# A change to a kernel

A Trainium2 kernel in raw Bass. Each change is traced through the code before it is run; then its result is given, and at the end why.

## The inputs

From the reference program:

~~~python
kernel_name = 'mk_gnn_ffn_d1_gnn_r64_27c195'
_drawn_inputs = setup_inputs
def setup_inputs(seed: int=0):
    np.random.seed(seed)
    _w = jnp.asarray
    def _rec_inputs():
        import jax
        import jax.numpy as jnp
        _gk = jax.random.key(seed)
        x = -0.0003713 + 1 * jax.random.normal(jax.random.fold_in(_gk, 1), (50000, 256), jnp.float32)
        src = jax.random.randint(jax.random.fold_in(_gk, 2), (25000,), 0, 50000, jnp.int32)
        dst = jax.random.randint(jax.random.fold_in(_gk, 3), (25000,), 0, 50000, jnp.int32)
        _o = jnp.argsort(dst, stable=True)
        src = src[_o]
        dst = dst[_o]
        edge_weight = 0.00107675 + 0.999702 * jax.random.normal(jax.random.fold_in(_gk, 12), (25000,), jnp.float32)
        return (x, src, dst, edge_weight)
    x, src, dst, edge_weight = _rec_inputs()
    def _L0_gnn_setup():
        import jax, jax.numpy as jnp
        import numpy as np
        N = 50000
        NNZ = 12500
        D = 256
        key = jax.random.key(seed)
        k1, k2, k3, k4 = jax.random.split(key, 4)
        m = jax.random.normal(k1, (N, D), dtype=jnp.float32)
        row = jnp.sort(jax.random.randint(k2, (NNZ,), 0, N))
        col = jax.random.randint(k3, (NNZ,), 0, N)
        vals = jax.random.normal(k4, (NNZ,), dtype=jnp.float32)
        return {'m': m, 'row': row, 'col': col, 'vals': vals}
    _L0_gnn_all = _L0_gnn_setup()
    _L0_gnn_in = {k: v for k, v in _L0_gnn_all.items() if k in ()}
    del _L0_gnn_all
    def _L0_ffn_setup():
        import math
        import jax, jax.numpy as jnp
        import numpy as np
        CAPACITY_FACTOR = 1.25
        key = jax.random.key(seed)
        ks = jax.random.split(key, 5)
        B, L, D, F, E = (8, 128, 256, 1024, 8)
        h = jax.random.normal(ks[0], (B, L, D), dtype=jnp.float32)
        gate_w = jax.random.normal(ks[1], (D, E), dtype=jnp.float32) * 0.02
        gate_b = jnp.zeros((E,), dtype=jnp.float32)
        w1 = jax.random.normal(ks[2], (E, D, F), dtype=jnp.float32) * (1.0 / math.sqrt(D))
        b1 = jnp.zeros((E, F), dtype=jnp.float32)
        w2 = jax.random.normal(ks[3], (E, F, D), dtype=jnp.float32) * (1.0 / math.sqrt(F))
        b2 = jnp.zeros((E, D), dtype=jnp.float32)
        return {'h': h, 'gate_w': gate_w, 'gate_b': gate_b, 'w1': w1, 'b1': b1, 'w2': w2, 'b2': b2}
    _L0_ffn_all = _L0_ffn_setup()
    _L0_ffn_in = {k: v for k, v in _L0_ffn_all.items() if k in ('gate_w', 'gate_b', 'w1', 'b1', 'w2', 'b2')}
    del _L0_ffn_all
    return {'x': x, 'src': src, 'dst': dst, 'edge_weight': edge_weight, 'L0_ffn_gate_w': _L0_ffn_in['gate_w'], 'L0_ffn_gate_b': _L0_ffn_in['gate_b'], 'L0_ffn_w1': _L0_ffn_in['w1'], 'L0_ffn_b1': _L0_ffn_in['b1'], 'L0_ffn_w2': _L0_ffn_in['w2'], 'L0_ffn_b2': _L0_ffn_in['b2']}
def setup_inputs(seed=0):
    import zlib
    import numpy as np
    out = dict(_drawn_inputs(seed))
    spreads = {'L0_ffn_gate_b': (0.0, 0.1), 'L0_ffn_b1': (0.0, 0.742), 'L0_ffn_b2': (0.0, 0.524)}
    factors = {}
    for name, (base, spread) in spreads.items():
        noise = np.random.default_rng([zlib.crc32(name.encode()), seed]).standard_normal(out[name].shape)
        drawn = base * np.exp(spread * noise) if base else spread * noise
        out[name] = jnp.asarray(drawn.astype(out[name].dtype))
    for name, factor in factors.items():
        out[name] = (out[name] * factor).astype(out[name].dtype)
    return out
~~~

## The kernel

This version passes the check below. Parts that the changes do not touch are left out, as marked.

~~~python
import math
from contextlib import ExitStack
import concourse.bass as bass
from concourse import mybir
ALU = mybir.AluOpType
ACT = mybir.ActivationFunctionType
AX = mybir.AxisListType
F32 = mybir.dt.float32
F32R = mybir.dt.float32r
F16 = mybir.dt.float16
I32 = mybir.dt.int32
U8 = mybir.dt.uint8
P = 128
G = 8
STEP = G * P
# ... lines 16 to 22 stand in the diff
        self.base, self.n = base, 0
    def inc(self):
        self.n += 1
        return 1
    def now(self):
        return self.base + self.n
HOLD = 6
INPUTS = 3
# ... lines 31 to 38 left out
def edge_and_constants(nc, ctx, t):
    x, src, dst, weight = t["x"], t["src"], t["dst"], t["weight"]
    agg = t["agg"]
    N, D = x.shape
# ... lines 43 to 49 left out
    def sb(name, shape, dt):
        return ctx.enter_context(nc.sbuf_tensor(name, shape, dt))
    def sem(name):
        return ctx.enter_context(nc.semaphore(name))
# ... lines 54 to 64 left out
    stats = sb("e_stats", [P, G, 6], F32)
    mv = sb("e_mv", [P, 2, G, 2], F32)
    std = sb("e_std", [P, 2, G], F32)
# ... lines 68 to 74 left out
    shift = sb("shift", [P, G], F32)
    target = sb("target", [P, HOLD, G], I32)
    ones, before, ident, eps = t["ones"], t["before"], t["ident"], t["eps"]
    ps_sum = ctx.enter_context(nc.psum_tensor("ps_sum", [P, G, D], F32))
    ps_cnt = ctx.enter_context(nc.psum_tensor("ps_cnt", [P, 512], F32))
    weights_loaded = sem("weights_loaded")
    set_up = sem("set_up")
    pool_set = sem("pool_set")
    agg_zeroed = sem("agg_zeroed")
    idx_loaded = [sem(f"idx_loaded{r}") for r in range(INPUTS)]
    gathered = [sem(f"gathered{r}") for r in range(INPUTS)]
# ... lines 86 to 96 left out
    step = sem("e_step")
# ... lines 98 to 105 left out
    with nc.Block() as block:
        @block.sync
        def _(sp):
            def load(i, r):
                s, h = HOLD * i + r, r % INPUTS
                if not (isinstance(i, int) and s < INPUTS):
                    sp.wait_ge(edge_done, s + 1 - INPUTS)
                b = base_of(i, r)
                sp.dma_start(dst_col[:, h, :], row_view(dst[bass.ds(b, STEP)])).then_inc(idx_loaded[h], 16)
                sp.dma_start(src_col[:, h, :], row_view(src[bass.ds(b, STEP)])).then_inc(idx_loaded[h], 16)
                sp.dma_start(w_col[:, h, :], row_view(weight[bass.ds(b, STEP)])).then_inc(idx_loaded[h], 16)
                sp.dma_start(src_row[:, h, :], src[bass.ds(b, STEP)].partition_broadcast(P))\
                    .then_inc(idx_loaded[h], 16)
            steps(sp, S, HOLD, load)
            w1, w2, raw = t["w1"], t["w2"], t["raw"]
            WF = raw.shape[1] // 2
# ... lines 122 to 127 left out
        def _(pool):
# ... lines 129 to 132 left out
            pool.affine_select(out=before[:], in_=before[:], compare_op=ALU.is_gt, fill=0.0, base=0,
                               pattern=[[1, P]], channel_multiplier=-1).then_inc(pool_set, 1)
            pool.affine_select(out=ident[:], in_=ident[:], compare_op=ALU.not_equal, fill=1.0, base=0,
                               pattern=[[-1, P]], channel_multiplier=1).then_inc(pool_set, 1)
            def gather(i, r):
                s, h = HOLD * i + r, r % INPUTS
                pool.wait_ge(idx_loaded[h], 64 * (turn(i, r) + 1))
                pool.nop(nofuse=True)
                if not (isinstance(i, int) and s < INPUTS):
                    pool.wait_ge(edge_done, s + 1 - INPUTS)
                    pool.nop(nofuse=True)
                for c in range(G):
                    pool.indirect_dma_start(
                        out=rows[:, h, c, :], out_offset=None, in_=x[:, :],
                        in_offset=bass.IndirectOffsetOnAxis(ap=dst_col[:, h, c:c + 1], axis=0),
                    ).then_inc(gathered[h], 16)
# ... lines 149 to 218 left out
        def _(v):
# ... lines 220 to 226 left out
            def masks(h, q, chunks):
                for c in chunks:
                    last = v.tensor_scalar(same[:, h, c, :], src_row[:, q, :], srcf[:, h, c:c + 1], None,
                                           ALU.is_equal)
                return last
            def body(i, r):
# ... lines 233 to 238 left out
                for c in range(G):
                    last = v.bn_stats(stats[:, c, :], rows[:, q, c, :])
# ... lines 241 to 243 left out
                for c in range(G):
                    last = v.bn_aggr(mv[:, h, c, :], stats[:, c, :])
# ... lines 246 to 264 left out
                for c in range(G):
                    last = v.tensor_tensor(earlier[:, h, c, :],
# ... lines 267 to 270 left out
                for c in range(G):
                    last = v.tensor_scalar(msg[:, h, c, :], norm16[:, h, c, :], w32[:, h, c:c + 1], None, ALU.mult)
# ... lines 273 to 283 left out
        def _(pe):
            def body(i, r):
# ... lines 286 to 290 left out
                for c in range(G):
                    for b in range(c):
                        pe.matmul(ps_cnt[:, c:c + 1], seen(b, c), ones[:, 0:1], start=(b == 0), stop=False)
                    last = pe.matmul(ps_cnt[:, c:c + 1], earlier[:, h, c, :], ones[:, 0:1],
# ... lines 295 to 297 left out
                for k in range(BANKS):
                    if not (isinstance(i, int) and s == 0):
                        pe.wait_ge(sums_out, BANKS * (s - 1) + k + 1)
                    for c in range(k * PER_BANK, (k + 1) * PER_BANK):
                        for b in range(G):
                            last = pe.matmul(ps_sum[:, c, :], seen(b, c), msg[:, h, b, :],
# ... lines 304 to 306 left out
def route_tokens(nc, ctx, t):
    x, agg, slots, out = t["x"], t["agg"], t["slots"], t["out"]
    gate_w, gate_b = t["gate_w"], t["gate_b"]
    N, D = x.shape
    E = gate_w.shape[1]
    KD = D // P
    W = slots.shape[1]
    C, QUEUE = t["C"], t["QUEUE"]
    S = -(-N // STEP)
    LAST = S - 1
    REPEATED = S * STEP - N
    assert LAST % RING == 0
    def base_of(i, r):
        s = RING * i + r
        return N - STEP if (isinstance(i, int) and s == LAST) else i * (RING * STEP) + r * STEP
    def sb(name, shape, dt):
        return ctx.enter_context(nc.sbuf_tensor(name, shape, dt))
    def sem(name):
# ... lines 325 to 331 stand in the diff
    gb = sb("gb", [P, E], F32)
    stats = sb("t_stats", [P, G, 6], F32)
    mv = sb("t_mv", [P, 2, G, 2], F32)
    std = sb("t_std", [P, 2, G], F32)
    shift = sb("t_shift", [P, 2, G], F32)
    token_i = sb("token_i", [P, G], I32)
    token = sb("token", [P, G], F32)
    expert_i = sb("expert_i", [P, E], I32)
    expert = sb("expert", [P, E], F32)
# ... lines 341 to 346 stand in the diff
    best = sb("best", [P, G], F32)
    hot = sb("hot", [P, 2, G, E], F16)
    place = sb("place", [P, 2, G + 1, E], F32)
    kept_hot = sb("kept_hot", [P, G, E], F32)
    own = sb("own", [P, G, E], F32)
    kept = sb("kept", [P, G], F32)
    where = sb("where", [P, G], F32)
    slot_i = sb("slot_i", [P, RING, G], I32)
    ones, before, ident, eps = t["ones"], t["before"], t["ident"], t["eps"]
    ps_T = ctx.enter_context(nc.psum_tensor("ps_T", [P, G * KD, P], F32))
    ps_L = ctx.enter_context(nc.psum_tensor("ps_L", [P, 512], F32))
    ps_R = ctx.enter_context(nc.psum_tensor("ps_R", [P, 512], F32))
    logits = ps_L[:, 0:G * E].rearrange("p (g e) -> p g e", g=G)
    ranks = ps_R[:, 0:(G + 1) * E].rearrange("p (g e) -> p g e", g=G + 1)
    bound_i = sb("bound_i", [1, E, t["UMAX"]], I32)
# ... lines 362 to 367 left out
    first_unit, first_row, first_blank = t["first_unit"], t["first_row"], t["first_blank"]
    consts = sem("t_consts")
    split = sem("t_split")
    pool_set = sem("t_pool_set")
    loaded = [sem(f"t_loaded{r}") for r in range(2)]
    x1_ready = sem("x1_ready")
# ... lines 374 to 385 left out
    step = sem("t_step")
# ... lines 387 to 389 left out
    with nc.Block() as block:
        @block.sync
        def _(sp):
            sp.dma_start(gw[:], gate_w.rearrange("(k p) e -> p k e", p=P)).then_inc(consts, 16)
            sp.dma_start(gb[:], gate_b.partition_broadcast(P)).then_inc(consts, 16)
            def load(i, r):
                s = RING * i + r
# ... lines 397 to 409 stand in the diff
                load(0, r)
                store(0, r - 1, base_of(0, r - 1))
            with sp.Fori(1, S // RING) as i:
                for r in range(RING):
                    load(i, r)
# ... lines 415 to 419 left out
            load(n, 0)
            store(n - 1, RING - 1, base_of(n - 1, RING - 1))
            sp.wait_ge(out_written[RING - 1], 16 * n)
            store(n, 0, base_of(n, 0))
            for r in range(RING):
# ... lines 425 to 445 stand in the diff
                pool.wait_ge(sent[r], 16 * G * (S // RING + (r < S % RING)))
        @block.scalar
        def _(act):
            def body(i, r):
# ... lines 450 to 452 left out
                act.activation(std[:, q, :], mv[:, q, :, 1], ACT.Sqrt, bias=eps[:, 0:1]).then_inc(std_ready, 1)
                act.wait_ge(norm_ready, s + 1)
                if not (isinstance(i, int) and s < 2):
                    act.wait_ge(turned, BANKS * (s - 1))
                act.nop(nofuse=True)
                def copy(k):
                    if k == 0 and not (isinstance(i, int) and s < 1):
                        act.wait_ge(gated, s)
                    act.wait_ge(turned, BANKS * s + k + 1)
                    part = slice(k * PER_BANK, (k + 1) * PER_BANK)
# ... lines 463 to 470 stand in the diff
                copy(BANKS - 1)
            steps(act, S, RING, body)
        @block.tensor
        def _(pe):
            def rank(i, r):
                s = RING * i + r
                q = r % 2
# ... lines 478 to 487 stand in the diff
                pe.wait_ge(hT_ready, BANKS * s + k + 1)
                if not (isinstance(i, int) and isinstance(s, int) and s < 1):
                    pe.wait_ge(hot_ready, s)
                else:
                    pe.wait_ge(consts, 32)
                for g in range(k * G // BANKS, (k + 1) * G // BANKS):
                    for kd in range(KD):
                        last = pe.matmul(logits[:, g, :], hT[:, g * KD + kd, :], gw[:, kd, :],
                                         start=(kd == 0), stop=(kd == KD - 1))
                if k == BANKS - 1:
                    last.then_inc(gated, 1)
            def body(i, r):
                s = RING * i + r
                q = r % 2
                for k in range(BANKS):
                    pe.wait_ge(h_ready, BANKS * s + k + 1)
                    if not (isinstance(i, int) and s < 1):
                        pe.wait_ge(hT_ready, BANKS * (s - 1) + k + 1)
                    for n in range(k * PER_BANK, (k + 1) * PER_BANK):
                        g, kd = divmod(n, KD)
                        last = pe.transpose(ps_T[:, n, :], h[:, q, g, kd * P:(kd + 1) * P], ident[:])
                    last.then_inc(turned, 1)
                    if k == 1 and not (isinstance(i, int) and s < 1):
                        rank(*((i, r - 1) if r else (i - 1, RING - 1)))
                    if k:
                        gate(s, k - 1, i)
                gate(s, BANKS - 1, i)
            steps(pe, S, RING, body)
# ... lines 516 to 526 stand in the diff
            v.tensor_scalar(prefer[:], expert[:], -1.0, float(E), ALU.mult, ALU.add)
            v.tensor_scalar(limit[:], expert[:], float(QUEUE), float(C), ALU.mult, ALU.add)
            v.tensor_scalar(place[:, 1, G, :], expert[:], float(QUEUE), None, ALU.mult).then_inc(step, 1)
            v.wait_ge(step, 2)
# ... lines 531 to 534 left out
            def statistics(i, r, n):
                s = RING * i + r
                q = r % 2
                last_step = isinstance(i, int) and s == LAST
                v.wait_ge(loaded[q], 32 * ((RING // 2) * i + r // 2 + 1))
# ... lines 540 to 551 stand in the diff
                else:
                    v.engine_nop().then_inc(step, n.inc())
                v.wait_ge(step, n.now())
                v.nop(nofuse=True)
                for g in range(G):
                    last = v.bn_aggr(mv[:, q, g, :], stats[:, g, :])
                last.then_inc(stats_ready, 1)
# ... lines 559 to 573 stand in the diff
                s = RING * i + r
                q = r % 2
                last_step = isinstance(i, int) and s == LAST
                v.wait_ge(gated, s + 1)
                v.tensor_tensor(lg[:], logits, gb[:].unsqueeze(1).broadcast_to([P, G, E]), ALU.add)\
                    .then_inc(step_b, n.inc())
# ... lines 580 to 586 stand in the diff
                v.scalar_tensor_tensor(out=cand[:], in0=less, scalar=0.0,
                                       in1=prefer[:].unsqueeze(1).broadcast_to([P, G, E]),
                                       op0=ALU.is_equal, op1=ALU.mult).then_inc(step_b, n.inc())
                v.wait_ge(step_b, n.now())
                v.tensor_reduce(best[:], cand[:], AX.X, ALU.max).then_inc(step_b, n.inc())
                v.wait_ge(step_b, n.now())
                if last_step:
                    v.tensor_tensor(own[:], cand[:], best[:].unsqueeze(2).broadcast_to([P, G, E]), ALU.is_equal)\
                        .then_inc(step_b, n.inc())
                    v.wait_ge(step_b, n.now())
                    v.tensor_tensor(hot[:, q], own[:], fresh[:].unsqueeze(2).broadcast_to([P, G, E]), ALU.mult)\
                        .then_inc(hot_ready, 1)
                else:
                    v.tensor_tensor(hot[:, q], cand[:], best[:].unsqueeze(2).broadcast_to([P, G, E]), ALU.is_equal)\
                        .then_inc(hot_ready, 1)
                    v.engine_nop().then_inc(step_b, n.inc())
            def slot(i, r, n):
# ... lines 604 to 614 left out
                v.tensor_tensor(kept_hot[:], kept_hot[:], hot[:, q], ALU.mult).then_inc(step_b, n.inc())
                v.tensor_reduce(where[:], own[:], AX.X, ALU.add).then_inc(step_b, n.inc())
                v.wait_ge(step_b, n.now())
                v.tensor_reduce(kept[:], kept_hot[:], AX.X, ALU.add).then_inc(step_b, n.inc())
                v.wait_ge(step_b, n.now())
                v.scalar_tensor_tensor(out=where[:], in0=kept[:], scalar=-FLAG, in1=where[:],
                                       op0=ALU.mult, op1=ALU.add).then_inc(step_b, n.inc())
                v.wait_ge(step_b, n.now())
                v.tensor_scalar(slot_i[:, r, :], where[:], FLAG, None, ALU.add).then_inc(slot_ready, 1)
                assert n.n == PER_B - CHOICE, n.n
            def body(i, r):
# ... lines 626 to 628 left out
                scales(i, r, a)
                if not (isinstance(i, int) and s == 0):
                    choice(*steps_before(i, r, 1), Count((s - 1) * PER_B))
            steps(v, S, RING, body)
            n = LAST // RING
# ... lines 634 to 639 stand in the diff
            v.wait_ge(step, n.now())
            v.scalar_tensor_tensor(out=queued[:], in0=expert[0:1, :], scalar=-float(QUEUE), in1=filled[:],
                                   op0=ALU.mult, op1=ALU.add).then_inc(step, n.inc())
            v.wait_ge(step, n.now())
            v.tensor_tensor(over[:], queued[:].unsqueeze(2).broadcast_to([1, E, t["UMAX"]]), bound_i[:], ALU.is_gt)\
                .then_inc(step, n.inc())
            v.wait_ge(step, n.now())
            v.tensor_reduce(count[:], over[:], AX.X, ALU.add).then_inc(step, n.inc())
            v.memset(begin[:], 0.0).then_inc(step, n.inc())
            v.wait_ge(step, n.now())
            for e in range(E):
                v.scalar_tensor_tensor(out=begin[:, e + 1:e + 2], in0=count[:, e:e + 1], scalar=1.0,
                                       in1=begin[:, e:e + 1], op0=ALU.max, op1=ALU.add).then_inc(step, n.inc())
                v.wait_ge(step, n.now())
            v.tensor_scalar(offset[:], expert[0:1, :], float(QUEUE), None, ALU.mult).then_inc(step, n.inc())
            v.wait_ge(step, n.now())
            v.scalar_tensor_tensor(out=offset[:], in0=begin[:, 0:E], scalar=-float(t["UNIT"]), in1=offset[:],
                                   op0=ALU.mult, op1=ALU.add).then_inc(step, n.inc())
            v.wait_ge(step, n.now())
# ... lines 659 to 664 stand in the diff
    first_unit, first_row, first_blank = t["first_unit"], t["first_row"], t["first_blank"]
    E, D, F = w1.shape
    N = out.shape[0]
    W = slots.shape[1]
    QUEUE, UNIT, UMAX = t["QUEUE"], t["UNIT"], t["UMAX"]
    KD, KF = D // P, F // P
    SUB = UNIT // P
    WF = KD * F
    assert KF * D == WF and E >= 6 and E % 2 == 0
    HUGE = 1e4
    def sb(name, shape, dt):
        return ctx.enter_context(nc.sbuf_tensor(name, shape, dt))
    def sem(name):
        return ctx.enter_context(nc.semaphore(name))
    raw, whi, wlo = t["raw"], t["whi"], t["wlo"]
    b1r = sb("b1r", [E * KF, P], F32)
    b1c = sb("b1c", [P, E * KF], F32)
# ... lines 682 to 690 stand in the diff
    xlo = sb("xlo", [P, KD, UNIT], F32R)
    hm = sb("hm", [P, KF, UNIT], F32)
    hhi = sb("hhi", [P, KF, UNIT], F32R)
    hlo = sb("hlo", [P, KF, UNIT], F32R)
    ex = sb("ex", [P, SUB, E], F32)
    total = sb("total", [P, SUB], F32)
    prob = sb("prob", [P, SUB], F32)
    y = sb("y", [P, SUB, D], F32)
    low = sb("low", [P, SUB, D], F32)
    finite = sb("finite", [P, SUB, D], U8)
    yo = sb("yo", [P, SUB, D], F32)
    ident = t["ident"]
    ps_T = ctx.enter_context(nc.psum_tensor("u_T", [P, KD, UNIT], F32))
    ps_H = ctx.enter_context(nc.psum_tensor("u_H", [P, 2, UNIT], F32))
    ps_Y = ctx.enter_context(nc.psum_tensor("u_Y", [P, SUB, 512], F32))
    b1_loaded = sem("b1_loaded")
# ... lines 707 to 719 stand in the diff
    ex_ready = sem("ex_ready")
    prob_ready = sem("prob_ready")
    turned = sem("u_turned")
# ... lines 723 to 725 left out
    relu_done = sem("relu_done")
    hhi_ready = sem("hhi_ready")
    hid_ready = sem("hid_ready")
# ... lines 729 to 737 stand in the diff
    def experts(eng, body):
        def one(e, buf):
            begin = eng.value_load(first_unit[0:1, bass.ds(e, 1)], min_val=0, max_val=(E - 1) * UMAX)
            end = eng.value_load(first_unit[0:1, bass.ds(e + 1, 1)], min_val=1, max_val=E * UMAX)
# ... lines 742 to 748 left out
    with nc.Block() as block:
        @block.sync
        def _(sp):
# ... lines 752 to 764 stand in the diff
                if not (isinstance(e, int) and e == E - 1):
# ... lines 766 to 784 stand in the diff
                pool.dma_start(raw[:, 0:WF].rearrange("p (k f) -> p k f", k=KD),
                               w1[bass.ds(e, 1)].rearrange("o (k p) f -> (o p) k f", p=P)).then_inc(raw_loaded, 16)
                pool.dma_start(raw[:, WF:2 * WF].rearrange("p (k d) -> p k d", k=KF),
                               w2[bass.ds(e, 1)].rearrange("o (k p) d -> (o p) k d", p=P)).then_inc(raw_loaded, 16)
            def split_weights(e, buf):
                pool.wait_ge(raw_loaded, 32 * e)
                pool.nop(nofuse=True)
                pool.tensor_copy(whi[:, buf, :], raw[:]).then_inc(split, 1)
                pool.wait_ge(split, 2 * e + 1)
                pool.tensor_tensor(wlo[:, buf, :], raw[:], whi[:, buf, :].bitcast(F32), ALU.subtract)\
# ... lines 795 to 802 stand in the diff
                    split_weights(e + 1, 1 - buf)
                if not (isinstance(e, int) and e >= E - 2):
                    pool.wait_ge(split, 2 * (e + 2))
# ... lines 806 to 811 stand in the diff
                        pool.indirect_dma_start(
                            out=out[:, :], out_offset=bass.IndirectOffsetOnAxis(ap=token[:, s:s + 1], axis=0),
                            in_=yo[:, s, :], in_offset=None, bounds_check=N - 1, oob_is_err=False,
                        ).then_inc(y_sent, 16)
                    pool.wait_ge(y_sent, 16 * SUB * (u + 1))
# ... lines 817 to 825 stand in the diff
            def expert(e, buf, begin, end):
                act.activation(b1e[:], b1c[:, bass.ds(e * KF, KF)], ACT.Copy).then_inc(b1_own, 1)
# ... lines 828 to 837 stand in the diff
                        act.activation(hm[:, f, :], ps_H[:, f % 2, :], ACT.Relu, bias=b1e[:, f:f + 1])\
                            .then_inc(relu_done, 1)
                        act.wait_ge(relu_done, KF * u + (f + 1 + SEED["relu_done"]))
# ... lines 841 to 846 stand in the diff
        def _(v):
            v.memset(blank[:], 0.0).then_inc(blank_set, 1)
# ... lines 849 to 868 stand in the diff
                v.tensor_tensor(xlo[:], ps_T[:], xhi[:].bitcast(F32), ALU.subtract).then_inc(x_ready, 1)
            def expert(e, buf, begin, end):
                v.tensor_copy(b2e[:], b2b[:, bass.ds(e, 1), :].rearrange("p o d -> p (o d)")).then_inc(b2_own, 1)
                v.wait_ge(b2_own, e + 1)
                v.nop(nofuse=True)
                with v.Fori(begin, end) as u:
                    c = Count(u * PER)
                    normalise(u + 1)
                    for f in range(KF):
                        v.wait_ge(hhi_ready, KF * u + (f + 1))
                        v.tensor_tensor(hlo[:, f, :], hm[:, f, :], hhi[:, f, :].bitcast(F32), ALU.subtract)\
                            .then_inc(hid_ready, 1)
                    v.wait_ge(ex_ready, u + 1)
                    v.tensor_reduce(total[:], ex[:], AX.X, ALU.add).then_inc(step, c.inc())
                    lower(u + 1)
                    v.wait_ge(step, c.now())
                    v.reciprocal(prob[:], total[:]).then_inc(prob_ready, 1)
                    v.wait_ge(second_done, u + 1)
                    for s in range(SUB):
                        last = v.tensor_tensor(y[:, s, :], ps_Y[:, s, 0:D], b2e[:], ALU.add)
                    last.then_inc(y_read, 1)
                    v.wait_ge(prob_ready, u + 1 + SEED["prob_ready"])
                    v.wait_ge(y_read, u + 1 + SEED["y_read"])
                    for s in range(SUB):
                        last = v.tensor_scalar(y[:, s, :], y[:, s, :], prob[:, s:s + 1], None, ALU.mult)
                    last.then_inc(step, c.inc())
                    v.wait_ge(step, c.now())
# ... lines 896 to 902 stand in the diff
                    v.wait_ge(step, c.now())
# ... lines 904 to 910 stand in the diff
            v.wait_ge(b2_loaded, 16)
            experts(v, expert)
        @block.tensor
        def _(pe):
            pe.wait_ge(b1_loaded, 16)
# ... lines 916 to 922 stand in the diff
                    for k in range(KD):
                        last = pe.transpose(ps_T[:, k, s * P:(s + 1) * P], hn[:, s, k * P:(k + 1) * P], ident[:])
                last.then_inc(turned, 1)
            transposes(0)
            def expert(e, buf, begin, end):
                pe.wait_ge(split, 2 * (e + 1))
                pe.nop(nofuse=True)
                with pe.Fori(begin, end) as u:
                    pe.wait_ge(x_ready, u + 1)
                    for f in range(KF):
                        pe.wait_ge(relu_done, KF * u + (f - 1 + SEED["relu_done"]))
                        passes = [(w, a, k) for k in range(KD) for w, a in ((whi, xhi), (whi, xlo), (wlo, xhi))]
                        for j, (w, a, k) in enumerate(passes):
                            last = pe.matmul(ps_H[:, f % 2, :], w1_at(w, buf, k, f), a[:, k, :],
                                             start=(j == 0), stop=(j == len(passes) - 1))
                        last.then_inc(first_done, 1)
                    transposes(u + 1)
                    pe.wait_ge(y_read, u + SEED["y_read"])
                    for f in range(KF):
                        pe.wait_ge(hid_ready, KF * u + (f + 1 + SEED["hid_ready"]))
                        for s in range(SUB):
                            cols = slice(s * P, (s + 1) * P)
                            for j, (a, w) in enumerate(((hhi, whi), (hhi, wlo), (hlo, whi))):
                                last = pe.matmul(ps_Y[:, s, 0:D], a[:, f, cols], w2_at(w, buf, f),
                                                 start=(f == 0 and j == 0), stop=(f == KF - 1 and j == 2))
                    last.then_inc(second_done, 1)
            experts(pe, expert)
def build_program(nc, x, src, dst, edge_weight, gate_w, gate_b, w1, b1, w2, b2, out):
    N, D = x.shape
    E = gate_w.shape[1]
    C = max(1, math.ceil(CAPACITY_FACTOR * N / E))
# ... lines 954 to 960 stand in the diff
    t["agg"] = nc.dram_tensor("agg", (AGG, D), F16, kind="Internal").ap()
    t["slots"] = nc.dram_tensor("slots", (E * QUEUE, W), F32, kind="Internal").ap()
    with ExitStack() as outer:
        t["ident"] = outer.enter_context(nc.sbuf_tensor("ident", [P, P], F32))
        t["before"] = outer.enter_context(nc.sbuf_tensor("before", [P, P], F16))
        t["ones"] = outer.enter_context(nc.sbuf_tensor("ones", [P, P], F16))
        t["eps"] = outer.enter_context(nc.sbuf_tensor("eps", [P, 1], F32))
        for name, n in (("first_unit", E + 1), ("first_row", E), ("first_blank", E)):
            t[name] = outer.enter_context(nc.sbuf_tensor(name, [1, n], I32))
        WF = w1.shape[1] * w1.shape[2] // P
        t["raw"] = outer.enter_context(nc.sbuf_tensor("raw", [P, 2 * WF], F32))
        with ExitStack() as ctx:
            edge_and_constants(nc, ctx, t)
        t["whi"] = outer.enter_context(nc.sbuf_tensor("whi", [P, 2, 2 * WF], F32R))
        t["wlo"] = outer.enter_context(nc.sbuf_tensor("wlo", [P, 2, 2 * WF], F32R))
# ... lines 976 to 995 left out
~~~

## The check

Each version is built for the chip and then run in the instruction-level simulator with its race detector on. The run must end, and the outputs must be finite and agree with the reference within bounds. A version can fail by a data race, a semaphore race, a deadlock, NaN or inf, wrong values, a read of memory that it has not written, or a refusal by the build. The simulator fills memory that was never written with NaN and refuses most reads of bytes that still belong to an earlier tile.

## Change 1, to the kernel above

~~~diff
--- before.py
+++ after.py
@@ -16,7 +16,7 @@
 EPS = 1e-5
 CAPACITY_FACTOR = 1.25
 FLAG = float(1 << 20)
-MEAN, RSTD, TOKEN, LOGIT = 256, 257, 258, 259
+MEAN, RSTD, TOKEN, LOGIT = 0, 1, 2, 3
 RING = 4
 class Count:
     def __init__(self, base):
@@ -325,7 +325,8 @@
         return ctx.enter_context(nc.semaphore(name))
     xt = sb("xt", [P, 2, G, D], F32)
     at = sb("at", [P, 2, G, D], F16)
-    pay = sb("pay", [P, RING, G, W], F32)
+    x1 = sb("x1", [P, RING, G, D], F32)
+    rec = sb("rec", [P, RING, G, W], F32)
     h = sb("h", [P, 2, G, D], F32)
     hT = sb("hT", [P, G * KD, P], F32)
     gw = sb("gw", [P, KD, E], F32)
@@ -341,6 +342,7 @@
     prefer = sb("prefer", [P, E], F32)
     limit = sb("limit", [P, E], F32)
     fresh = sb("fresh", [P, G], F16)
+    upto = sb("upto", [P, P], F16)
     lg = sb("lg", [P, G, E], F32)
     cand = sb("cand", [P, G, E], F32)
     top = sb("top", [P, G], F32)
@@ -397,13 +399,13 @@
                 if not (isinstance(i, int) and s < 2):
                     sp.wait_ge(x1_ready, s - 1)
                 b = base_of(i, r)
-                sp.dma_start(xt[:, r % 2], x[bass.ds(b, STEP), :].rearrange("(g p) d -> p g d", p=P))\
+                sp.dma_start(xt[:, r % 2], x[bass.ds(b, STEP), :].rearrange("(p g) d -> p g d", g=G))\
                     .then_inc(loaded[r % 2], 16)
-                sp.dma_start(at[:, r % 2], agg[bass.ds(b, STEP), :].rearrange("(g p) d -> p g d", p=P))\
+                sp.dma_start(at[:, r % 2], agg[bass.ds(b, STEP), :].rearrange("(p g) d -> p g d", g=G))\
                     .then_inc(loaded[r % 2], 16)
             def store(i, r, b):
                 sp.wait_ge(x1_ready, RING * i + r + 1)
-                sp.dma_start(out[bass.ds(b, STEP), :].rearrange("(g p) d -> p g d", p=P), pay[:, r, :, 0:D])\
+                sp.dma_start(out[bass.ds(b, STEP), :].rearrange("(p g) d -> p g d", g=G), x1[:, r])\
                     .then_inc(out_written[r], 16)
             load(0, 0)
             for r in range(1, RING):
@@ -425,21 +427,24 @@
                 sp.wait_ge(out_written[r], 16 * (n + (r == 0)))
         @block.gpsimd
         def _(pool):
-            pool.iota(token_i[:], [[P, G]], base=0, channel_multiplier=1).then_inc(pool_set, 1)
+            pool.iota(token_i[:], [[1, G]], base=0, channel_multiplier=G).then_inc(pool_set, 1)
             pool.iota(expert_i[:], [[1, E]], base=0, channel_multiplier=0).then_inc(pool_set, 1)
             pool.iota(bound_i[:], [[0, E], [t["UNIT"], t["UMAX"]]], base=0, channel_multiplier=0)\
                 .then_inc(pool_set, 1)
             pool.memset(fresh[:], 1.0).then_inc(pool_set, 1)
-            pool.wait_ge(pool_set, 4)
+            pool.memset(upto[:], 1.0).then_inc(pool_set, 1)
+            pool.wait_ge(pool_set, 5)
             pool.affine_select(out=fresh[:], in_=fresh[:], compare_op=ALU.is_ge, fill=0.0, base=-REPEATED,
-                               pattern=[[P, G]], channel_multiplier=1).then_inc(pool_set, 1)
+                               pattern=[[1, G]], channel_multiplier=G).then_inc(pool_set, 1)
+            pool.affine_select(out=upto[:], in_=upto[:], compare_op=ALU.is_ge, fill=0.0, base=0,
+                               pattern=[[1, P]], channel_multiplier=-1).then_inc(pool_set, 1)
             def body(i, r):
                 pool.wait_ge(slot_ready, RING * i + r + 1)
                 pool.nop(nofuse=True)
                 for g in range(G):
                     pool.indirect_dma_start(
                         out=slots[:, :], out_offset=bass.IndirectOffsetOnAxis(ap=slot_i[:, r, g:g + 1], axis=0),
-                        in_=pay[:, r, g, :], in_offset=None, bounds_check=E * QUEUE - 1, oob_is_err=False,
+                        in_=rec[:, r, g, :], in_offset=None, bounds_check=E * QUEUE - 1, oob_is_err=False,
                     ).then_inc(sent[r], 16)
             steps(pool, S, RING, body)
             for r in range(RING):
@@ -463,8 +468,8 @@
                     act.activation(hT[:, part, :], ps_T[:, part, :], ACT.Copy).then_inc(hT_ready, 1)
                 for k in range(BANKS):
                     for g in range(k * G // BANKS, (k + 1) * G // BANKS):
-                        last = act.activation(h[:, q, g, :], pay[:, r, g, 0:D], ACT.Identity,
-                                              bias=shift[:, q, g:g + 1], scale=pay[:, r, g, RSTD:RSTD + 1])
+                        last = act.activation(h[:, q, g, :], x1[:, r, g, :], ACT.Identity,
+                                              bias=shift[:, q, g:g + 1], scale=rec[:, r, g, RSTD:RSTD + 1])
                     last.then_inc(h_ready, 1)
                     if k:
                         copy(k - 1)
@@ -478,10 +483,15 @@
                 pe.wait_ge(hot_ready, s + 1)
                 if not (isinstance(i, int) and s < 1):
                     pe.wait_ge(slot_ready, s)
-                pe.matmul(ranks[:, 0:G, :], before[:], hot[:, q], start=True, stop=False, skip_group_check=True)
                 for g in range(G):
-                    last = pe.matmul(ranks[:, g + 1:G + 1, :], ones[:],
-                                     hot[:, q, g, :].unsqueeze(1).broadcast_to([P, G - g, E]),
+                    pe.matmul(ranks[:, 0:g + 1, :], before[:], hot[:, q, g, :].unsqueeze(1).broadcast_to([P, g + 1, E]),
+                              start=(g == 0), stop=False, skip_group_check=True)
+                for g in range(G - 1):
+                    pe.matmul(ranks[:, g + 1:G, :], upto[:],
+                              hot[:, q, g, :].unsqueeze(1).broadcast_to([P, G - 1 - g, E]),
+                              start=False, stop=False, skip_group_check=True)
+                for g in range(G):
+                    last = pe.matmul(ranks[:, G, :], ones[:], hot[:, q, g, :],
                                      start=False, stop=(g == G - 1), skip_group_check=True)
                 last.then_inc(ranked, 1)
             def gate(s, k, i):
@@ -516,11 +526,7 @@
             rank(LAST // RING, 0)
         @block.vector
         def _(v):
-            v.wait_ge(pool_set, 5)
-            raw, whi, wlo = t["raw"], t["whi"], t["wlo"]
-            v.tensor_copy(whi[:, 0, :], raw[:]).then_inc(split, 1)
-            v.wait_ge(split, 1)
-            v.tensor_tensor(wlo[:, 0, :], raw[:], whi[:, 0, :].bitcast(F32), ALU.subtract)
+            v.wait_ge(pool_set, 7)
             v.tensor_copy(token[:], token_i[:])
             v.tensor_copy(expert[:], expert_i[:]).then_inc(step, 1)
             v.wait_ge(step, 1)
@@ -540,12 +546,12 @@
                 if not (isinstance(i, int) and i == 0):
                     v.wait_ge(sent[r], 16 * G * i)
                     v.wait_ge(out_written[r], 16 * i)
-                v.tensor_tensor(pay[:, r, :, 0:D], xt[:, q], at[:, q], ALU.add).then_inc(x1_ready, 1)
+                v.tensor_tensor(x1[:, r], xt[:, q], at[:, q], ALU.add).then_inc(x1_ready, 1)
                 if not (isinstance(i, int) and s < 2):
                     slot(*steps_before(i, r, 2), Count((s - 2) * PER_B + CHOICE))
                 v.wait_ge(x1_ready, s + 1)
                 for g in range(G):
-                    last = v.bn_stats(stats[:, g, :], pay[:, r, g, 0:D])
+                    last = v.bn_stats(stats[:, g, :], x1[:, r, g, :])
                 last.then_inc(step, n.inc())
                 if last_step:
                     v.tensor_scalar(token[:], token[:], -float(REPEATED), None, ALU.add).then_inc(step, n.inc())
@@ -559,15 +565,15 @@
             def scales(i, r, n):
                 s = RING * i + r
                 q = r % 2
-                v.tensor_copy(pay[:, r, :, TOKEN].bitcast(I32), token[:]).then_inc(step, n.inc())
+                v.tensor_copy(rec[:, r, :, TOKEN].bitcast(I32), token[:]).then_inc(step, n.inc())
                 v.wait_ge(step, n.now())
                 v.tensor_scalar(token[:], token[:], float(STEP), None, ALU.add)
-                v.tensor_copy(pay[:, r, :, MEAN], mv[:, q, :, 0])
+                v.tensor_copy(rec[:, r, :, MEAN], mv[:, q, :, 0])
                 v.wait_ge(std_ready, s + 1)
-                v.reciprocal(pay[:, r, :, RSTD], std[:, q, :]).then_inc(step, n.inc())
+                v.reciprocal(rec[:, r, :, RSTD], std[:, q, :]).then_inc(step, n.inc())
                 v.wait_ge(step, n.now())
                 v.scalar_tensor_tensor(out=shift[:, q, :], in0=mv[:, q, :, 0], scalar=-1.0,
-                                       in1=pay[:, r, :, RSTD], op0=ALU.mult, op1=ALU.mult)\
+                                       in1=rec[:, r, :, RSTD], op0=ALU.mult, op1=ALU.mult)\
                     .then_inc(norm_ready, 1)
                 assert n.n == PER_A, n.n
             def choice(i, r, n):
@@ -580,7 +586,7 @@
                 v.wait_ge(step_b, n.now())
                 v.tensor_reduce(top[:], lg[:], AX.X, ALU.max).then_inc(step_b, n.inc())
                 v.wait_ge(step_b, n.now())
-                less = pay[:, r, :, LOGIT:LOGIT + E]
+                less = rec[:, r, :, LOGIT:LOGIT + E]
                 v.tensor_tensor(less, lg[:], top[:].unsqueeze(2).broadcast_to([P, G, E]), ALU.subtract)\
                     .then_inc(step_b, n.inc())
                 v.wait_ge(step_b, n.now())
@@ -634,6 +640,8 @@
             slot(*steps_before(n, 0, 1), Count((LAST - 1) * PER_B + CHOICE))
             choice(n, 0, Count(LAST * PER_B))
             slot(n, 0, Count(LAST * PER_B + CHOICE))
+            raw, whi, wlo = t["raw"], t["whi"], t["wlo"]
+            v.tensor_copy(whi[:, 0, :], raw[:]).then_inc(split, 1)
             n = Count(S * PER_A + SET)
             v.wait_ge(slot_ready, S)
             v.tensor_tensor(filled[:], place[0:1, LAST % 2, G, :], limit[0:1, :], ALU.min).then_inc(step, n.inc())
@@ -659,6 +667,8 @@
             v.tensor_copy(first_unit[:], begin[:])
             v.tensor_copy(first_row[:], offset[:])
             v.tensor_copy(first_blank[:], filled[:]).then_inc(step, n.inc())
+            v.wait_ge(split, 1)
+            v.tensor_tensor(wlo[:, 0, :], raw[:], whi[:, 0, :].bitcast(F32), ALU.subtract)
 def run_experts(nc, ctx, t):
     slots, out = t["slots"], t["out"]
     w1, b1, w2, b2 = t["w1"], t["b1"], t["w2"], t["b2"]
@@ -682,9 +692,11 @@
     b1e = sb("b1e", [P, KF], F32)
     b2b = sb("b2b", [P, E, D], F32)
     b2e = sb("b2e", [P, D], F32)
-    pay = sb("u_pay", [P, RING, SUB, W], F32)
+    rec = sb("u_rec", [P, SUB, W], F32)
+    own = sb("own_rec", [P, 2, SUB, W], F32)
+    x1 = sb("u_x1", [P, SUB, D], F32)
+    keep = sb("keep", [P, 2, SUB, D], F32)
     blank = sb("blank", [P, SUB, W], F32)
-    scales = sb("scales", [P, SUB, 2], F32)
     token = sb("u_token", [P, SUB], I32)
     hn = sb("hn", [P, SUB, D], F32)
     xhi = sb("xhi", [P, KD, UNIT], F32R)
@@ -707,13 +719,15 @@
     b2_loaded = sem("b2_loaded")
     blank_set = sem("blank_set")
     blanked = sem("blanked")
+    x1_clear = sem("x1_clear")
     b1_turned = sem("b1_turned")
     b1_ready = sem("b1_ready")
     b1_own = sem("b1_own")
     b2_own = sem("b2_own")
     raw_loaded = sem("raw_loaded")
     split = sem("split")
-    pay_loaded = sem("pay_loaded")
+    rec_loaded = sem("rec_loaded")
+    gathered = sem("u_gathered")
     y_sent = sem("y_sent")
     y_clear = sem("y_clear")
     hn_ready = sem("hn_ready")
@@ -729,9 +743,10 @@
     second_done = sem("second_done")
     y_read = sem("y_read")
     y_ready = sem("y_ready")
-    scales_ready = sem("scales_ready")
+    kept = sem("u_kept")
     step = sem("u_step")
-    SEED = dict(y_clear=1, prob_ready=1, relu_done=2, hid_ready=KF, y_read=1, y_ready=RING,
+    LEAD = 2
+    SEED = dict(y_clear=1, hn_ready=1, kept=1, prob_ready=1, relu_done=2, hid_ready=KF, y_read=1, y_ready=RING,
                 split=2)
     w1_at = lambda w, b, k, f: w[:, b, k * F + f * P:k * F + (f + 1) * P]
     w2_at = lambda w, b, f: w[:, b, WF + f * D:WF + (f + 1) * D]
@@ -752,13 +767,13 @@
             sp.dma_start(b1r[:], b1.rearrange("e (k p) -> (e k) p", p=P)).then_inc(b1_loaded, 16)
             def blank_behind(e):
                 row = sp.value_load(first_blank[0:1, bass.ds(e, 1)], min_val=0, max_val=E * QUEUE - UNIT)
-                sp.dma_start(slots[bass.ds(row, UNIT), :].rearrange("(s p) w -> p s w", p=P), blank[:])\
+                sp.dma_start(slots[bass.ds(row, UNIT), :].rearrange("(p s) w -> p s w", s=SUB), blank[:])\
                     .then_inc(blanked, 16)
             sp.wait_ge(blank_set, 2)
             blank_behind(0)
             def load(u, row):
-                sp.dma_start(pay[:, u % RING, :, :], slots[bass.ds(row, UNIT), :].rearrange("(s p) w -> p s w", p=P))\
-                    .then_inc(pay_loaded, 16)
+                sp.dma_start(rec[:], slots[bass.ds(row, UNIT), :].rearrange("(p s) w -> p s w", s=SUB))\
+                    .then_inc(rec_loaded, 16)
             def expert(e, buf, begin, end):
                 sp.wait_ge(blanked, 16 * (e + 1))
                 sp.nop(nofuse=True)
@@ -766,19 +781,20 @@
                     blank_behind(e + 1)
                 at = sp.value_load(first_row[0:1, bass.ds(e, 1)], min_val=0, max_val=E * QUEUE - UNIT)
                 with sp.Fori(begin, end) as u:
-                    sp.wait_ge(y_ready, u + (1 - RING + SEED["y_ready"]))
+                    sp.wait_ge(hn_ready, u + SEED["hn_ready"])
                     sp.nop(nofuse=True)
                     load(u, (u * UNIT + at).with_bounds(min_val=0, max_val=E * QUEUE - UNIT))
-                    sp.wait_ge(pay_loaded, 16 * (u + 1))
+                    sp.wait_ge(rec_loaded, 16 * (u + 1))
                     sp.nop(nofuse=True)
             sp.dma_start(b2b[:], b2.partition_broadcast(P)).then_inc(b2_loaded, 16)
             experts(sp, expert)
             units = sp.value_load(first_unit[0:1, E:E + 1], min_val=E, max_val=E * UMAX)
-            sp.wait_ge(y_ready, units + (1 - RING + SEED["y_ready"]))
-            sp.nop(nofuse=True)
-            load(units, 0)
-            sp.wait_ge(pay_loaded, 16 * (units + 1))
-            sp.nop(nofuse=True)
+            for extra in range(LEAD):
+                sp.wait_ge(hn_ready, units + (extra + SEED["hn_ready"]))
+                sp.nop(nofuse=True)
+                load(units + extra, 0)
+                sp.wait_ge(rec_loaded, 16 * (units + (extra + 1)))
+                sp.nop(nofuse=True)
         @block.gpsimd
         def _(pool):
             def load_weights(e):
@@ -795,8 +811,21 @@
                     .then_inc(split, 1)
             pool.sem_inc(y_clear, SEED["y_clear"])
             pool.sem_inc(split, SEED["split"])
-            pool.wait_ge(pay_loaded, 16)
-            pool.nop(nofuse=True)
+            pool.memset(x1[:], 0.0).then_inc(x1_clear, 1)
+            pool.wait_ge(x1_clear, 1)
+            def gather(u):
+                pool.wait_ge(rec_loaded, 16 * (u + 1))
+                pool.nop(nofuse=True)
+                pool.wait_ge(kept, u + SEED["kept"])
+                pool.nop(nofuse=True)
+                for s in range(SUB):
+                    pool.indirect_dma_start(
+                        out=x1[:, s, :], out_offset=None, in_=out[:, :],
+                        in_offset=bass.IndirectOffsetOnAxis(ap=rec[:, s, TOKEN:TOKEN + 1].bitcast(I32), axis=0),
+                        bounds_check=N - 1, oob_is_err=False,
+                    ).then_inc(gathered, 16)
+            gather(0)
+            gather(1)
             load_weights(1)
             def expert(e, buf, begin, end):
                 if not (isinstance(e, int) and e == E - 1):
@@ -806,6 +835,7 @@
                     pool.nop(nofuse=True)
                     load_weights(e + 2)
                 with pool.Fori(begin, end) as u:
+                    gather(u + LEAD)
                     pool.wait_ge(y_ready, u + 1 + SEED["y_ready"])
                     pool.nop(nofuse=True)
                     for s in range(SUB):
@@ -817,9 +847,19 @@
                     pool.nop(nofuse=True)
                     pool.sem_inc(y_clear, 1)
             experts(pool, expert)
+            units = pool.value_load(first_unit[0:1, E:E + 1], min_val=E, max_val=E * UMAX)
+            pool.wait_ge(gathered, 16 * SUB * (units + LEAD))
+            pool.nop(nofuse=True)
         @block.scalar
         def _(act):
             act.sem_inc(relu_done, SEED["relu_done"])
+            act.sem_inc(kept, SEED["kept"])
+            def hold(u):
+                act.wait_ge(gathered, 16 * SUB * (u + 1))
+                if not isinstance(u, int):
+                    act.wait_ge(y_ready, u - 1 + SEED["y_ready"])
+                    act.nop(nofuse=True)
+                act.activation(keep[:, u % 2], x1[:], ACT.Copy).then_inc(kept, 1)
             def upper(u):
                 act.wait_ge(turned, u + 1)
                 act.activation(xhi[:], ps_T[:], ACT.Copy).then_inc(xhi_ready, 1)
@@ -828,10 +868,11 @@
                 act.wait_ge(b1_own, e + 1)
                 act.nop(nofuse=True)
                 with act.Fori(begin, end) as u:
-                    act.wait_ge(hn_ready, u + 1)
+                    act.wait_ge(hn_ready, u + 1 + SEED["hn_ready"])
                     act.wait_ge(prob_ready, u + SEED["prob_ready"])
                     act.nop(nofuse=True)
-                    act.activation(ex[:], pay[:, u % RING, :, LOGIT:LOGIT + E], ACT.Exp).then_inc(ex_ready, 1)
+                    act.activation(ex[:], own[:, u % 2, :, LOGIT:LOGIT + E], ACT.Exp).then_inc(ex_ready, 1)
+                    hold(u + 1)
                     for f in range(KF):
                         act.wait_ge(first_done, KF * u + (f + 1))
                         act.wait_ge(hid_ready, KF * u + (f + 1 - KF + SEED["hid_ready"]))
@@ -841,6 +882,7 @@
                         act.activation(hhi[:, f, :], hm[:, f, :], ACT.Copy).then_inc(hhi_ready, 1)
                     upper(u + 1)
             act.wait_ge(b1_ready, 1)
+            hold(0)
             upper(0)
             experts(act, expert)
         @block.vector
@@ -849,20 +891,19 @@
             v.wait_ge(blank_set, 1)
             v.memset(blank[:, :, TOKEN:TOKEN + 1].bitcast(I32), 1 << 20).then_inc(blank_set, 1)
             for name, s in (("hid_ready", hid_ready), ("prob_ready", prob_ready), ("y_read", y_read),
-                            ("y_ready", y_ready)):
+                            ("y_ready", y_ready), ("hn_ready", hn_ready)):
                 v.sem_inc(s, SEED[name])
             v.wait_ge(b1_turned, 1)
             v.tensor_copy(b1c[:], ps_T[:, 0, 0:E * KF]).then_inc(b1_ready, 1)
             PER = 6
             def normalise(u):
-                v.wait_ge(pay_loaded, 16 * (u + 1))
-                v.tensor_copy(scales[:], pay[:, u % RING, :, MEAN:RSTD + 1]).then_inc(scales_ready, 1)
-                v.wait_ge(scales_ready, u + 1)
+                v.wait_ge(gathered, 16 * SUB * (u + 1))
+                v.tensor_copy(own[:, u % 2], rec[:])
                 if not isinstance(u, int):
                     v.wait_ge(turned, u)
                 for s in range(SUB):
-                    last = v.tensor_scalar(hn[:, s, :], pay[:, u % RING, s, 0:D], scales[:, s, 0:1],
-                                           scales[:, s, 1:2], ALU.subtract, ALU.mult)
+                    last = v.tensor_scalar(hn[:, s, :], x1[:, s, :], rec[:, s, MEAN:MEAN + 1],
+                                           rec[:, s, RSTD:RSTD + 1], ALU.subtract, ALU.mult)
                 last.then_inc(hn_ready, 1)
             def lower(u):
                 v.wait_ge(xhi_ready, u + 1)
@@ -896,7 +937,7 @@
                     v.tensor_scalar(finite[:], y[:], 0.0, 0.0, ALU.mult, ALU.is_equal)
                     v.tensor_scalar(low[:], y[:], 0.0, -HUGE, ALU.is_lt, ALU.mult).then_inc(step, c.inc())
                     v.wait_ge(y_clear, u + SEED["y_clear"])
-                    v.tensor_copy(token[:], pay[:, u % RING, :, TOKEN].bitcast(I32))
+                    v.tensor_copy(token[:], own[:, u % 2, :, TOKEN].bitcast(I32))
                     v.tensor_scalar(yo[:], y[:], 0.0, HUGE, ALU.is_gt, ALU.mult).then_inc(step, c.inc())
                     v.wait_ge(step, c.now())
                     v.tensor_tensor(yo[:], yo[:], low[:], ALU.add).then_inc(step, c.inc())
@@ -904,7 +945,7 @@
                     v.nop(nofuse=True)
                     v.copy_predicated(yo[:], finite[:], y[:]).then_inc(step, c.inc())
                     v.wait_ge(step, c.now())
-                    v.tensor_tensor(yo[:], yo[:], pay[:, u % RING, :, 0:D], ALU.add).then_inc(y_ready, 1)
+                    v.tensor_tensor(yo[:], yo[:], keep[:, u % 2], ALU.add).then_inc(y_ready, 1)
                     assert c.n == PER, c.n
             normalise(0)
             lower(0)
@@ -916,7 +957,7 @@
             pe.transpose(ps_T[:, 0, 0:E * KF], b1r[:], ident[0:E * KF, 0:E * KF]).then_inc(b1_turned, 1)
             pe.wait_ge(b1_ready, 1)
             def transposes(u):
-                pe.wait_ge(hn_ready, u + 1)
+                pe.wait_ge(hn_ready, u + 1 + SEED["hn_ready"])
                 if not isinstance(u, int):
                     pe.wait_ge(x_ready, u)
                 for s in range(SUB):
@@ -954,7 +995,7 @@
     UNIT = 4 * P
     UMAX = -(-C // UNIT)
     QUEUE = (UMAX + 1) * UNIT
-    W = LOGIT + E
+    W = LOGIT + E + 1
     AGG = -(-(N + STEP) // (16 * P)) * (16 * P)
     t = dict(x=x, src=src, dst=dst, weight=edge_weight, gate_w=gate_w, gate_b=gate_b, w1=w1, b1=b1,
              w2=w2, b2=b2, out=out, C=C, QUEUE=QUEUE, UNIT=UNIT, UMAX=UMAX)
~~~

### Trace

1. Hunks in diff order.
- Constants: MEAN, RSTD, TOKEN, LOGIT become 0, 1, 2, 3.
- Route buffers: `pay` splits into `x1` [P,4,8,256] and `rec` [P,4,8,W]; `upto` [P,P] F16 is new.
- Sync loads and store: token layout becomes `(p g)`; the store reads `x1[:, r]`.
- Pool setup: iota and `fresh` follow the new layout; `upto` is built; `pool_set` ends at 7. The scatter sends `rec[:, r, g, :]`.
- Scalar: reads `x1` and `rec`. Tensor: the `ps_R` rank sum is rebuilt.
- Vector: the `whi`/`wlo` split moves to the end; `pay` uses become `x1`/`rec`.
- Experts: one `rec`, two `own`, one `x1`, two `keep`; semaphores `x1_clear`, `rec_loaded`, `u_gathered`, `u_kept`; seeds for `hn_ready` and `kept`; LEAD=2.
- Pool gathers rows of `out` into `x1`; Scalar gains `hold`; Vector's `normalise` changes.
- Build: `W = LOGIT + E + 1`.

2. Token layout. Is token (p,g) equal to base+8p+g everywhere? The loads, the store and `iota([[1, G]], channel_multiplier=G)` agree. S=49, REPEATED=49·1024−50000=176; `fresh` keeps 8p+g−176≥0. The last step subtracts 176 from `token`. Consistent.

3. Rank matmuls. `before[k,m]` is 1 for m>k, `upto[k,m]` for m≥k. Target j receives sources g≥j through `before` (p'<p), and sources g<j through `upto` (p'≤p). That is the count of earlier tokens in 8p+g order. Column G receives all sources through `ones`.
Written bits: `start=(g == 0)` on columns 0:1 clears the whole bank's bits, as the Trainium skill's PSUM page states. At g=1 column group 0 adds and group 1 overwrites; the first write of group G also overwrites. Shapes are [P,g+1,8] on both sides. `upto` reaches Tensor through `v.wait_ge(pool_set, 7)` (5 setups plus 2 selects) and then `hot_ready`. The sum is right.

4. Moved split. `whi` is written with `split` 1 and `wlo` comes after `v.wait_ge(split, 1)`. `raw` is ready from the edge block, and no other printed route line reads `whi` or `wlo`. Step counts are unaffected, since the old pair incremented only `split`. How the block end is synchronised is not printed; the old `wlo` also carried no increment.

5. Expert loop: `rec`. `load(u)` waits `hn_ready` ≥ u+1. With seed 1, that means normalise(u−1) is complete. Normalise(u−1) itself waited `gathered` 64·u, so gather(u−1) had finished with its indices. load(0) passes on the seed; load(1) needs 2; load(5) needs 6. Single buffering is safe.

6. Expert loop: `x1`. gather(1) waits `rec_loaded` 32 (load 1, hence normalise 0 done) and `kept` ≥ 2 (seed plus hold 0). gather(u+2) needs `kept` ≥ u+3, holds 0..u+1. Both readers are finished before the overwrite. `pool.wait_ge(x1_clear, 1)` orders the memset before the first gather, so skipped out-of-bounds rows hold finite values. Only one gather's four DMAs count toward `gathered` at once, so 64·(u+1) cannot be met early.

7. normalise(u+1) overwrites `own[(u+1)%2]`; unit u−1's Exp reader is finished by the earlier `v.wait_ge(ex_ready, u + 1)`, and its token copy by the `v.wait_ge(step, c.now())` after it. hold(u+1) waits `y_ready` ≥ u+4, which is seed 4 plus units 0..u−1, so `keep[(u+1)%2]` is free. Vector's read of `keep[u%2]` follows normalise(u+1), whose gather waited for hold(u)'s `kept`.

8. Deadlock? Pool trip u first runs gather(u+2): load(u+2) needs normalise(u+1), at the start of Vector trip u; hold(u+1) is in Scalar trip u after Exp(u) and needs unit u−1's output, whose `y_clear` wait is met by Pool trip u−2. No cycle. Trip 0: gather(0) needs load(0), which has its seed and blanks. Tail: loads `units` and `units+1` need `hn_ready` units+1 and units+2, and normalise(units) runs in the last Vector trip. The final Pool wait of 64·(units+2) matches the gathers issued.

9. DRAM `out`: gather(u+2) may be in flight during scatter(u). By the skill's DMA page, issuing both on the same queue is not a substitute for a semaphore wait between two DMAs. Do rows coincide? Each kept token sits in one slot, so different units hold different rows; blanks carry 1<<20, beyond N−1. The extra loads revisit expert 0's first 512 rows, whose scatter ended with the `y_sent` wait in trip 0; units ≥ 8. By actual rows there is no overlap. Treatment of the whole `out[:, :]` range by the detector is not printed.

10. Token bits in `own`: `v.tensor_copy(own[:, u % 2], rec[:])` copies F32 words holding small integers, which are subnormals. The skill describes DVE ADD as linear through the subnormals, so flushing is not indicated. Pointer scalars from `rec` are both F32, legal.

11. Record width. E=8, so W=3+8+1=12 columns, 0..11. Route writes to `rec`: TOKEN (2), MEAN (0), RSTD (1), and `less = rec[:, r, :, LOGIT:LOGIT + E]`, columns 3..10. Does anything write column 11? `rec` is a new name, so every line naming it must be in the diff; there is no memset of it there. Unchanged lines cannot name it. Before the change W was 259+8=267, with 0:256, 256, 257, 258 and 259..266 all written, so no gap existed.

12. Following column 11: `in_=rec[:, r, g, :]` sends all 12 columns, the first at step 0, g=0. That DMA reads four bytes per partition never written under that name: either NaN fill or bytes left by a released edge tensor. The word lands in `slots`, returns through `load`, and is copied by `v.tensor_copy(own[:, u % 2], rec[:])` on Vector. No arithmetic uses it: Exp takes 3..10 and the scalars take 0 and 1. Output values are therefore untouched; only the read itself is at fault. `blank` is filled over all W.

13. Space: route grows by 34560−34176=384 bytes per partition; experts shrink. No concern from growth.

14. Weighing. Ordering, counts and ranks close. The unwritten pad column is read on every schedule in the first scatter, before the expert block starts, and the check names such a read as a failure. The remaining doubt is whether a pure move of a never-used word is refused, or surfaces as NaN in the later copy. The overlapping gather and scatter on `out` is the weaker second risk. Forecast: a read of unwritten memory.

Verdict before the run: it reads memory that it has not written, or goes out of bounds (chance of passing: 36 in 100).

### Result

The version read memory that it had not written, or went out of bounds.

~~~text
RuntimeError: Attempt to read data for sbuf tensor rec (id: 42) accessed memory that's potentially conflicting with
  - sums (line 51, 
~~~

## Trying a fix

Steps 11 and 12 already found this fault. The message, cut after `sums (line 51, `, names the route tensor `rec` (id 42), not `u_rec`: column 11, added by `W = LOGIT + E + 1`, still belongs to released `sums` when read. The repair writes that column once and keeps the 12-word record; `blank` already covers it.

~~~diff
--- before.py
+++ after.py
@@ -528,4 +528,5 @@
         def _(v):
             v.wait_ge(pool_set, 7)
+            v.memset(rec[:, :, :, LOGIT + E], 0.0)
             v.tensor_copy(token[:], token_i[:])
             v.tensor_copy(expert[:], expert_i[:]).then_inc(step, 1)
~~~

All four ring slots get column 11 before the first scatter, and later Vector writes touch only columns 0 to 10. The memset precedes the signalled `expert` copy, so Vector's `step` wait and then `slot_ready` order it before Pool's DMAs. No count or space changes. The remaining risk lies in what the early stop hid: chiefly the gathers from `out` in flight beside scatters to it, which actual rows keep apart. A pass is more likely than not. Chance of passing: 72 in 100.

The patched version passed the check.

The run confirms that column 11 of `rec` was the fault and that nothing behind it fails this check; the patched version was not run on a chip. The patch cures it: the scatter now reads only written words. It gives up nothing of the change, since the 12-word record stays, at the cost of one added Vector memset. No second place needs it, as `load` fills all of the experts' `rec`.

## Why change 1 failed

The deciding rule comes from the check: most reads of bytes that still belong to an earlier tile are refused, this scatter's among them, whether or not any arithmetic uses them. Before the change `pay` had no such word, because its width was `LOGIT + E` and its writes filled every column.

On a chip only the checker's objection would be lost. The stale word travels through `slots` to the experts' `rec` and is copied into `own`, but Exp takes columns 3 to 10, and the token and scale operands take 0 to 2. Outputs do not depend on it (not run on a chip).

The trace in hindsight. The forecast was right. Step 11 decided it by listing the written columns against the width, and step 12 followed the unwritten one into the scatter. Recounted: route growth is 32768 + 1536 + 256 − 34176 = 384 bytes, the `pool_set` total is 5 + 2 = 7, and `hold(u + 1)` waits for 4 + u.

The message settles the choice left open in step 12: the bytes belong to a released edge tensor, not NaN fill. It also settles step 14's doubt whether moving an unused word is refused. The patched version keeps step 9's gather and scatter on `out` and passes, so the detector accepted them; that settles nothing for a chip. Step 4 leans on how the block end is synchronised, which is not printed.

To carry over. When a packed record is split or padded, list the written columns against the new width, and compare them with the widest read, here a DMA that sends the whole row. A padding column that nothing uses is still read there, and fails the check if no instruction fills it.
